# A change to a kernel

A Trainium2 kernel in raw Bass. Each change is traced through the code before it is run; then its result is given, and at the end why.

## The inputs

From the reference program:

~~~python
kernel_name = 'mk_prb_d2_jaxref_r8_1ff470'
~~~

The reference program's inputs, by name, type and shape:

~~~text
L0_attn_x: float32 [32, 256, 128]
L0_attn_Wq: float32 [128, 128]
L0_attn_bq: float32 [128]
L0_attn_Wk: float32 [128, 128]
L0_attn_bk: float32 [128]
L0_attn_Wv: float32 [128, 128]
L0_attn_bv: float32 [128]
L0_attn_Wo: float32 [128, 128]
L0_attn_bo: float32 [128]
L0_attn_g: float32 [16]
L0_attn_Wg1: float32 [64, 128]
L0_attn_bg1: float32 [64]
L0_attn_Wg2: float32 [16, 64]
L0_attn_bg2: float32 [16]
L0_ffn_Wr1: float32 [128, 32]
L0_ffn_br1: float32 [32]
L0_ffn_Wr2: float32 [32, 8]
L0_ffn_br2: float32 [8]
L0_ffn_Ws1: float32 [128, 512]
L0_ffn_bs1: float32 [512]
L0_ffn_Ws2: float32 [512, 128]
L0_ffn_bs2: float32 [128]
L0_ffn_We1: float32 [8, 128, 512]
L0_ffn_be1: float32 [8, 512]
L0_ffn_We2: float32 [8, 512, 128]
L0_ffn_be2: float32 [8, 128]
L1_attn_A_re: float32 [128, 64]
L1_attn_A_im: float32 [128, 64]
L1_attn_log_dt: float32 [128]
L1_attn_C_re: float32 [128, 64]
L1_attn_C_im: float32 [128, 64]
L1_attn_D: float32 [128]
L1_attn_W_out: float32 [128, 256]
L1_attn_b_out: float32 [256]
L1_attn_gamma: float32 [128]
L1_attn_beta: float32 [128]
L1_ffn_attn_nw: float32 [128]
L1_ffn_attn_nb: float32 [128]
L1_ffn_wg: float32 [128, 8]
L1_ffn_inter_w: float32 [8, 128, 512]
L1_ffn_inter_b: float32 [8, 512]
L1_ffn_output_w: float32 [8, 512, 128]
L1_ffn_output_b: float32 [8, 128]
L1_ffn_res_inter_w: float32 [128, 512]
L1_ffn_res_inter_b: float32 [512]
L1_ffn_res_output_w: float32 [512, 128]
L1_ffn_res_output_b: float32 [128]
L1_ffn_res_coef: float32 [128, 2]
~~~

## The kernel

This version passes the check below. Parts that the changes do not touch are left out, as marked.

~~~python
from contextlib import ExitStack, contextmanager
import numpy as np
import concourse.bass as bass
from concourse import mybir
F32 = mybir.dt.float32
F16 = mybir.dt.float16
ALU = mybir.AluOpType
ACT = mybir.ActivationFunctionType
AX = mybir.AxisListType
P = 128
B, T, D = 32, 256, 128
TOKENS = B * T
TILES = TOKENS // P
H, DK = 16, 8
HG = 64
E = 8
# ... lines 17 to 22 left out
GROUP = 4
GROUPS = TILES // GROUP
GN = GROUP * P
STACK = 4 * DK
VW = 32
PAIRS = H // 2
LOW = 16
CH = 16
KPAD = P + T
WCOLS = E + 2
LOT = 256
LOTS = (2 * TOKENS // LOT + E, TOKENS // LOT)
UNROLL = 4
BLANK = 8
# ... lines 37 to 42 left out
ROW = D + 4
# ... lines 44 to 48 left out
C_ID, C_TRI, C_JREV, C_LAG, C_MASK = 0, 128, 256, 264, 296
# ... lines 50 to 53 left out
R_BQKV, R_BOUT, R_GAMMA, R_BETA = 0, 384, 640, 768
R_BO = 896
R_END = R_BO + D
class Chain:
    def __init__(self, engine, sem, first=0):
        self.engine, self.sem, self.first, self.n = engine, sem, first, 0
# ... lines 60 to 74 left out
def wait_from(engine, sem, value):
    if isinstance(value, int) and value <= 0:
        return
    engine.wait_ge(sem, value)
def staggered(engine, steps, count=GROUPS, buffers=2):
# ... lines 80 to 92 left out
def build(nc, a, out):
    with ExitStack() as ctx:
        def sb(name, shape, dt=F32):
            return ctx.enter_context(nc.sbuf_tensor(name, shape, dt))
        ps = ctx.enter_context(nc.psum_tensor("ps", [P, 8, 512], F32))
        stream = sb("stream", [P, TILES, D])
        xT = sb("xT", [P, TOKENS])
        cst = sb("cst", [P, C_END])
        rows = sb("rows", [P, R_END])
        ident16 = sb("ident16", [P, P], F16)
# ... lines 103 to 114 left out
        ident = cst[:, C_ID:C_ID + P]
# ... lines 116 to 131 left out
        with ExitStack() as layer:
            m["hsum"] = layer.enter_context(nc.sbuf_tensor("hsum", [HG, B], F32))
            m["gate"] = layer.enter_context(nc.sbuf_tensor("gate", [P, B], F32))
# ... lines 135 to 145 left out
def load_all(nc, a, m):
    with nc.semaphore("loaded") as loaded, nc.Block() as block:
        @block.sync
        def _(sp):
            sp.dma_start(m["cst"][:, :], a["cst"]).then_inc(loaded, 16)
            sp.dma_start(m["rows"][:, :], a["rows"]).then_inc(loaded, 16)
# ... lines 152 to 155 left out
            dve.tensor_copy(m["ident16"][:, :], m["ident"])
            dve.memset(m["power"][:, :], -0.5)
def conv_kernel(nc, a, m):
    ps, cst, ident = m["ps"], m["cst"], m["ident"]
# ... lines 160 to 165 left out
    with ExitStack() as ctx:
        def sb(name, shape, dt=F32):
            return ctx.enter_context(nc.sbuf_tensor(name, shape, dt))
# ... lines 169 to 177 left out
        sem, block = ctx.enter_context(stage(nc, "k_",
            ("loaded", "dt", "args", "expo", "sine", "pair", "turned", "copied", "product", "taps",
                "zeroed", "cleaned", "blank", "numbered", "chain")))
# ... lines 181 to 190 left out
        def _(sp):
# ... lines 192 to 195 left out
            rows = BLANK * P
# ... lines 197 to 218 left out
        def _(act):
            act.wait_ge(sem["loaded"], 16)
            act.activation(dt1[:, :], log_dt, ACT.Exp).then_inc(sem["dt"], 1)
            act.wait_ge(sem["args"], 1)
            act.activation(decay[:, :, :], decay[:, :, :], ACT.Exp).then_inc(sem["expo"], 1)
# ... lines 224 to 226 left out
            for q in range(L2 // 4):
                act.wait_ge(sem["turned"], q + 1)
# ... lines 229 to 232 left out
            act.dma_start(m["kernel_dram"][:, T:KPAD], zero[:, :]).then_inc(m["kernel_stored"], 16)
# ... lines 234 to 236 left out
        def _(dve):
# ... lines 238 to 248 left out
            tt(decay[:, :, :], dre.unsqueeze(1).broadcast_to([P, L2, NS]), lag, ALU.mult).then_inc(sem["args"], 1)
# ... lines 250 to 307 left out
        def _(pe):
            pe.wait_ge(sem["pair"], 1)
            for q in range(L2 // 4):
# ... lines 311 to 315 left out
                ins.then_inc(sem["turned"], 1)
            pe.wait_ge(sem["copied"], L2 // 4)
            for g in range(LOW):
                bank = ps[:, 4 + g // 4, P * (g % 4):P * (g % 4) + P]
# ... lines 320 to 324 left out
def norm_and_router(nc, a, m):
    ps, stream, xT, ident = m["ps"], m["stream"], m["xT"], m["ident"]
    with ExitStack() as ctx:
        def sb(name, shape, dt=F32):
            return ctx.enter_context(nc.sbuf_tensor(name, shape, dt))
# ... lines 330 to 338 left out
        sem, block = ctx.enter_context(stage(nc, "n_",
            ("loaded", "ones", "kept", "xn_ready", "turned", "xT_ready", "hidden_ready", "relu_ready", "gelu_done",
                "logits_ready", "logits_copied", "stats", "moments", "raised", "rstd")))
# ... lines 342 to 359 left out
        def _(dve):
            dve.memset(hidden[R1:R1 + 1, :, :], 1.0).then_inc(sem["ones"], 1)
            def measure(g, u):
                moments(dve, sem, g, stream, g * GROUP, stats[:, u], mv[:, u], rstd[:, u], m["post"], EPS)
            def normalise(g, u):
                dve.wait_ge(sem["rstd"], g + 1)
                wait_from(dve, sem["turned"], g - 1)
                wait_from(dve, sem["kept"], g - 1)
                for k in range(GROUP):
                    ins = dve.tensor_scalar(xn[:, u, k, :], tile_of(stream, g * GROUP + k),
                                            mv[:, u, k, 0:1], rstd[:, u, k:k + 1], ALU.subtract, ALU.mult)
                ins.then_inc(sem["xn_ready"], 1)
# ... lines 372 to 379 left out
        def _(pe):
            pe.wait_ge(sem["loaded"], 48)
            pe.wait_ge(sem["ones"], 1)
            def turn(g, u):
# ... lines 384 to 387 left out
                ins.then_inc(sem["turned"], 1)
# ... lines 389 to 404 left out
        def _(act):
            act.wait_ge(sem["loaded"], 48)
            def take_xT(g, u):
                act.wait_ge(sem["turned"], g + 1)
                act.copy(xT[:, bass.ds(g * GN, GN)], ps[:, u, :]).then_inc(sem["xT_ready"], 1)
# ... lines 410 to 420 left out
def first_of(c, dve, mask, value, best, tmp, jrev):
    wide = lambda t: t.unsqueeze(2).broadcast_to([P, TILES, E])
# ... lines 423 to 427 left out
def softmax_parts(c, dve, act_done, args_ready, logits, top, z, total):
    wide = lambda t: t.unsqueeze(2).broadcast_to(list(z.shape))
    c.link(dve.tensor_reduce(top[:, :], logits, AX.X, ALU.max))
    dve.tensor_tensor(z[:, :, :], logits, wide(top[:, :]), ALU.subtract).then_inc(args_ready, 1)
# ... lines 432 to 435 left out
def top2(nc, a, m):
    ps, cst, weights = m["ps"], m["cst"], m["weights"]
    with ExitStack() as ctx:
        def sb(name, shape, dt=F32):
            return ctx.enter_context(nc.sbuf_tensor(name, shape, dt))
# ... lines 441 to 448 left out
        before = sb("before2", [P, E, TILES])
        lots = sb("lots", [P, 4, E])
        reached = sb("reached", [P, LOTS[0], E])
        sem, block = ctx.enter_context(stage(nc, "t_",
            ("loaded", "args", "expo", "gate", "gated", "mask", "counts", "chain")))
        jrev = cst[:, C_JREV:C_JREV + E].unsqueeze(1).broadcast_to([P, TILES, E])
# ... lines 455 to 459 left out
        def _(pe):
            pe.wait_ge(sem["loaded"], 32)
            pe.matmul(ps[:, 0, 0:B], wg2[:, :], m["hsum"][:, :], start=True, stop=True).then_inc(sem["gate"], 1)
            count(pe, m, sem, chosen, ones)
        @block.scalar
        def _(act):
            act.wait_ge(sem["loaded"], 32)
            act.wait_ge(sem["gate"], 1)
            act.activation(m["gate"][:, :], ps[:, 0, 0:B], ACT.Sigmoid, bias=gb[:, 0:1], scale=1.0 / T)
            act.activation(gs[:, :], gb[:, 1:2], ACT.Sigmoid).then_inc(sem["gated"], 1)
            act.wait_ge(sem["args"], 1)
            act.activation(z[:, :, :], z[:, :, :], ACT.Exp).then_inc(sem["expo"], 1)
            act.wait_ge(sem["args"], 2)
            act.activation(v[2][:, :], v[2][:, :], ACT.Exp, scale=0.5).then_inc(sem["expo"], 1)
        @block.vector
        def _(dve):
# ... lines 476 to 478 left out
            c.did(ts(m["gate"][:, :], m["gate"][:, :], gs[:, :], None, ALU.mult))
# ... lines 480 to 486 left out
            tt(v[2][:, :], v[1][:, :], v[0][:, :], ALU.subtract).then_inc(sem["args"], 1)
            dve.wait_ge(sem["expo"], 2)
            c.link(ts(v[3][:, :], v[2][:, :], 1.0, None, ALU.add))
            c.link(dve.reciprocal(v[3][:, :], v[3][:, :]))
            c.link(tt(v[2][:, :], v[2][:, :], v[3][:, :], ALU.mult))
            c.did(tt(m["rowbuf"][:, :, ROW_DW], v[3][:, :], v[2][:, :], ALU.subtract))
# ... lines 493 to 497 left out
            size, end, start, tmp = (lots[:, k, :] for k in range(4))
            c.link(ts(tmp, size, 1.0 / LOT, 0.5 - 0.5 / LOT, ALU.mult, ALU.add))
            c.link(ts(tmp, tmp, 1.5 * 2.0 ** 23, None, ALU.add))
            c.link(ts(tmp, tmp, -1.5 * 2.0 ** 23, None, ALU.add))
            c.link(dve.tensor_tensor_scan(end, ones[:, 0:E], tmp, 0.0, ALU.mult, ALU.add))
            c.link(tt(start, end, tmp, ALU.subtract))
            c.link(dve.scalar_tensor_tensor(place[:, :, :], start.unsqueeze(1).broadcast_to([P, TILES, E]),
                                            float(LOT), place[:, :, :], ALU.mult, ALU.add))
            for choice, mask in enumerate((mask1, mask2)):
                c.link(tt(z[:, :, :], mask[:, :, :], place[:, :, :], ALU.mult))
                c.link(dve.tensor_reduce(v[4][:, :], z[:, :, :], AX.X, ALU.add))
                c.link(dve.tensor_copy(m["slots"][:, choice, :], v[4][:, :]))
            n = LOTS[0]
            c.link(tt(reached[:, :, :], cst[:, C_COUNT:C_COUNT + n].unsqueeze(2).broadcast_to([P, n, E]),
                      end.unsqueeze(1).broadcast_to([P, n, E]), ALU.is_ge))
            c.link(dve.tensor_reduce(m["table"][:, :], reached[:, :, :], AX.X, ALU.add))
            c.link(ts(m["table"][:, :], m["table"][:, :], float(E - 1), None, ALU.min))
# ... lines 515 to 554 stand in the diff
            sp.dma_start(wo[:, :], a["wo"]).then_inc(sem["loaded"], 16)
            sp.dma_start(m["packs"][:, :, :], a["experts0"][:, 0:E, :]).then_inc(m["packs_loaded"], 16)
# ... lines 557 to 701 stand in the diff
                                  AX.X, ALU.add).then_inc(sem["summed"], 1)
            def roots(b):
                dve.wait_ge(sem["summed"], b + 1)
                inverse_roots(Chain(dve, sem["norms"], b * ROOT_STEPS), rn, guess, root)
            def unit(b):
                dve.tensor_tensor(sq[:, :, :].rearrange("p t (h d) -> p (t h) d", d=DK),
# ... lines 708 to 791 stand in the diff
    pe.matmul(m["ps"][:, 1, :], m["cst"][:, C_TRI:C_TRI + P], flat, start=True, stop=True)
    pe.matmul(m["ps"][:, 2, :], ones[:, :], flat, start=True, stop=True).then_inc(sem["counts"], 1)
def places(c, dve, ps, ones, before, place, total):
    totals = ps[:, 2, :].rearrange("p (t e) -> p e t", e=E)
    for e in range(E):
        ins = dve.tensor_tensor_scan(before[:, e, :], ones[:, 0:TILES], totals[:, e, :], 0.0, ALU.mult, ALU.add)
    c.link(ins)
    c.link(dve.tensor_copy(total, before[:, :, TILES - 1]))
    c.link(dve.tensor_tensor(before[:, :, :], before[:, :, :], totals, ALU.subtract))
    c.link(dve.tensor_tensor(place[:, :, :], ps[:, 1, :].rearrange("p (t e) -> p t e", e=E),
                             before[:, :, :].rearrange("p e t -> p t e"), ALU.add))
def scatter_tile(pool, m, layer, tile, choice):
    where = m["slots"][:, choice, tile:tile + 1]
    return pool.indirect_dma_start(m["slot_dram"][layer], bass.IndirectOffsetOnAxis(ap=where, axis=0),
                                   m["rowbuf"][:, tile, :], None)
def grouped(nc, a, m, layer):
    ps, ident = m["ps"], m["ident"]
    lots = LOTS[layer]
    act_func = (ACT.Silu, ACT.Gelu_apprx_tanh)[layer]
    HALVES = LOT // P
    with ExitStack() as ctx:
        def sb(name, shape, dt=F32):
            return ctx.enter_context(nc.sbuf_tensor(f"{name}_{layer}", shape, dt))
# ... lines 815 to 817 left out
        rows = sb("slot_rows", [P, UNROLL, HALVES, ROW])
        xs = sb("slot_x", [P, 2, LOT])
        hidden = sb("slot_h", [P, 2, KI, LOT])
        first = sb("first", [P, UNROLL, HALVES])
# ... lines 822 to 824 left out
        sem, block = ctx.enter_context(stage(nc, f"r{layer}_",
            ["loaded", "own_ready", "turned", "x_ready", "upped", "hidden_ready", "downed",
                "first_ready", "picked", "weight_ready", "biased", "y_ready", "y_seen", "y_free"]
               + [f"rows{j}" for j in range(UNROLL)] + [f"sent{j}" for j in range(UNROLL)]))
        slots = m["slot_dram"][layer][0:lots * LOT, :].rearrange("(t p j) d -> p t (j d)", p=P, j=HALVES)
        @block.sync
        def _(sp):
            sp.dma_start(nwb[:, :], a["nwb"]).then_inc(sem["loaded"], 16)
            with sp.Fori(0, lots // UNROLL) as i:
                for j in range(UNROLL):
                    sp.wait_ge(sem["downed"], i * UNROLL + j + 1)
                    sp.wait_ge(sem["weight_ready"], i * UNROLL + j + 1)
                    sp.dma_start(rows[:, j, :, :].rearrange("p h d -> p (h d)"),
                                 slots[:, bass.ds(i * UNROLL + j, 1), :].rearrange("p t d -> p (t d)"))\
                      .then_inc(sem[f"rows{j}"], 16)
# ... lines 840 to 842 left out
        def _(dve):
            def get_own(t, j):
                dve.wait_ge(sem["downed"], t + 1)
                e = dve.value_load(m["table_int"][0:1, bass.ds(t, 1)], min_val=0, max_val=E - 1)
                dve.tensor_copy(own[:, j, :], packs[:, bass.ds(e, 1), :].rearrange("p e n -> p (e n)"))\
                    .then_inc(sem["own_ready"], 1)
                dve.wait_ge(sem[f"rows{j}"], rows_loaded(t, j))
                dve.wait_ge(sem["y_free"], t + 1)
                dve.tensor_scalar(first[:, j, :], rows[:, j, :, ROW_E1], m["table"][:, bass.ds(t, 1)], None,
                                  ALU.is_equal).then_inc(sem["first_ready"], 1)
                dve.wait_ge(sem["first_ready"], t + 1)
                dve.scalar_tensor_tensor(where[:, j, :], first[:, j, :], -float(TOKENS), rows[:, j, :, ROW_ID],
                                         ALU.mult, ALU.add)
                dve.tensor_tensor(weight[:, j, :], first[:, j, :], rows[:, j, :, ROW_DW], ALU.mult)\
                    .then_inc(sem["picked"], 1)
                dve.wait_ge(sem["picked"], t + 1)
                dve.tensor_tensor(weight[:, j, :], weight[:, j, :], rows[:, j, :, ROW_W2], ALU.add)\
                    .then_inc(sem["weight_ready"], 1)
            def take_x(t, j):
                dve.wait_ge(sem["turned"], t + 1)
                dve.wait_ge(sem["upped"], (t + 1) * 2)
                x, xT = xs[:, j % 2, :], ps[:, 4 + j % 2, 0:LOT]
                if layer:
                    ins = dve.tensor_scalar(x, xT, nwb[:, 0:1], nwb[:, 1:2], ALU.mult, ALU.add)
                else:
                    ins = dve.tensor_copy(x, xT)
# ... lines 869 to 882 left out
            dve.wait_ge(sem["loaded"], 16)
# ... lines 884 to 901 left out
        def _(pe):
            pe.sem_inc(sem["downed"], UNROLL)
            pe.sem_inc(sem["upped"], 4)
            def turn(t, j):
                pe.wait_ge(sem[f"rows{j}"], rows_loaded(t, j))
# ... lines 907 to 909 left out
                ins.then_inc(sem["turned"], 1)
# ... lines 911 to 942 left out
def shared0_and_gate1(nc, a, m):
    ps, stream, xT, ident, z = m["ps"], m["stream"], m["xT"], m["ident"], m["xn"]
    pack = m["pack0"]
    BUFFERS = 2
    with ExitStack() as ctx:
        def sb(name, shape, dt=F32):
            return ctx.enter_context(nc.sbuf_tensor(name, shape, dt))
# ... lines 950 to 956 left out
        spread, roots = sb("spread_n", [P, 2, 2, GROUP]), sb("roots_n", [P, 2, 2, GROUP])
        offset = sb("offset_n", [P, 2, GROUP])
        xn = sb("xn_n", [P, 2, GROUP, D])
        sem, block = ctx.enter_context(stage(nc, "e0_",
            ("loaded", "upped", "hidden_ready", "downed", "bias_ready", "paired", "summed", "chain", "consumed",
                "raised", "roots", "offset", "xn_ready", "z_ready", "kept", "turned", "aT_ready", "logits", "taken")
            + tuple(f"routed{u}" for u in range(BUFFERS))))
# ... lines 964 to 977 left out
        def _(pool):
# ... lines 979 to 983 left out
            for g in range(GROUPS):
# ... lines 985 to 989 left out
                pool.tensor_tensor(roots[:, g % 2, :, :].rearrange("p c k -> p (c k)"),
                                   spread[:, g % 2, :, :].rearrange("p c k -> p (c k)"),
                                   m["power"][:, :], ALU.pow).then_inc(sem["roots"], 1)
        @block.tensor
        def _(pe):
# ... lines 995 to 1000 left out
            def make_out(g):
                pe.wait_ge(sem["hidden_ready"], (g + 1) * KI)
                if g >= 2:
                    pe.wait_ge(sem["summed"], g - 1)
# ... lines 1005 to 1010 left out
            def turn(g):
# ... lines 1012 to 1016 left out
                ins.then_inc(sem["turned"], 1)
            def make_logits(g):
# ... lines 1019 to 1021 left out
                for k in range(GROUP):
                    n = (E + 2) * k
                    first = g * GN + P * k
# ... lines 1025 to 1028 left out
            pe.wait_ge(sem["loaded"], 32)
# ... lines 1030 to 1041 left out
        def _(act):
# ... lines 1043 to 1049 left out
            def normalise(g):
                act.wait_ge(sem["offset"], g + 1)
                if g >= 2:
                    act.wait_ge(sem["kept"], g - 1)
                u = g % 2
                for k in range(GROUP):
                    ins = act.activation(xn[:, u, k, :], stream[:, g * GROUP + k, :], ACT.Identity,
                                         bias=offset[:, u, k:k + 1], scale=roots[:, u, 0, k:k + 1])
                ins.then_inc(sem["xn_ready"], 1)
# ... lines 1059 to 1065 left out
            def take_aT(g):
                act.wait_ge(sem["turned"], g + 1)
                act.activation(xT[:, columns(g)], ps[:, 6, :], ACT.Identity, bias=nwb[:, 1:2],
                               scale=nwb[:, 0:1]).then_inc(sem["aT_ready"], 1)
            act.wait_ge(m["pack0_loaded"], 16)
            activate(0, range(KI))
            act.wait_ge(sem["loaded"], 32)
# ... lines 1073 to 1083 left out
        def _(dve):
# ... lines 1085 to 1099 left out
            def add_and_measure(g):
                u = g % 2
                dve.wait_ge(sem["downed"], g + 1)
                tt(result[:, :, :], ps[:, 4 + u, :].rearrange("p (k d) -> p k d", d=D),
                   out_bias[:, :].unsqueeze(1).broadcast_to([P, GROUP, D]), ALU.add).then_inc(sem["summed"], 1)
                dve.wait_ge(sem["summed"], g + 1)
# ... lines 1106 to 1119 left out
                dve.wait_ge(sem["roots"], g + 1)
# ... lines 1121 to 1136 left out
def shared1(nc, a, m):
    ps, stream, xT, weights = m["ps"], m["stream"], m["xT"], m["weights"]
    with ExitStack() as ctx:
        def sb(name, shape, dt=F32):
            return ctx.enter_context(nc.sbuf_tensor(name, shape, dt))
# ... lines 1142 to 1144 left out
        sem, block = ctx.enter_context(stage(nc, "e1_",
            ("loaded", "upped", "hidden_ready", "downed", "summed", "added", "scattered")))
# ... lines 1147 to 1152 left out
        def _(pool):
            for t in range(TILES):
                pool.wait_ge(sem["hidden_ready"], t + 1)
                scatter_tile(pool, m, 1, t, 0).then_inc(sem["scattered"], 16)
            pool.wait_ge(sem["scattered"], 16 * TILES)
        @block.tensor
        def _(pe):
# ... lines 1160 to 1165 left out
            def make_out(g):
                pe.wait_ge(sem["hidden_ready"], (g + 1) * KI)
                if g >= 2:
                    pe.wait_ge(sem["summed"], g - 1)
# ... lines 1170 to 1175 left out
            pe.wait_ge(sem["loaded"], 16)
# ... lines 1177 to 1183 left out
            act.wait_ge(sem["loaded"], 16)
# ... lines 1185 to 1192 left out
        def _(dve):
            dve.wait_ge(sem["loaded"], 16)
            for g in range(GROUPS):
                dve.wait_ge(sem["downed"], g + 1)
                if g:
                    dve.wait_ge(sem["added"], g)
                dve.tensor_tensor(result[:, :, :], ps[:, 4 + g % 2, :].rearrange("p (k d) -> p k d", d=D),
                                  pack[:, P_OUT:PACK].unsqueeze(1).broadcast_to([P, GROUP, D]),
                                  ALU.add).then_inc(sem["summed"], 1)
                dve.wait_ge(sem["summed"], g + 1)
# ... lines 1203 to 1206 left out
                ins.then_inc(sem["added"], 1)
def add_routed(nc, m, out):
    stream = m["stream"]
    buffers = 4
    with ExitStack() as ctx:
        routed = ctx.enter_context(nc.sbuf_tensor("routed1", [P, buffers, GROUP, D], F32))
        sem, block = ctx.enter_context(stage(nc, "z_", ["added", "stored"] + [f"routed{u}" for u in range(buffers)]))
        y = m["y_dram"][1][0:TOKENS, :].rearrange("(t p) d -> p t d", p=P)
        @block.sync
        def _(sp):
            def load(g, u):
                wait_from(sp, sem["added"], g - buffers + 1)
                sp.dma_start(routed[:, u, :, :], y[:, bass.ds(g * GROUP, GROUP), :]).then_inc(sem[f"routed{u}"], 16)
            staggered(sp, [(load, 0)], GROUPS, buffers)
        @block.vector
        def _(dve):
            def add(g, u):
                dve.wait_ge(sem[f"routed{u}"], g * (16 // buffers) + (16 - 16 // buffers * u))
                tiles = stream[:, bass.ds(g * GROUP, GROUP), :]
                dve.tensor_tensor(tiles, tiles, routed[:, u, :, :], ALU.add).then_inc(sem["added"], 1)
            staggered(dve, [(add, 0)], GROUPS, buffers)
        @block.scalar
        def _(act):
            def store(g, u):
                act.wait_ge(sem["added"], g + 1)
                tiles = bass.ds(g * GROUP, GROUP)
                act.dma_start(out[:, tiles, :], stream[:, tiles, :]).then_inc(sem["stored"], 16)
# ... lines 1234 to 1239 left out
        ins = dve.bn_stats(stats[:, k, :], tile_of(source, first + k))
# ... lines 1241 to 1244 left out
        ins = dve.bn_aggr(mv[:, k, :], stats[:, k, :])
# ... lines 1246 to 1262 left out
def convolve(nc, a, m):
    ps, z, ident = m["ps"], m["xn"], m["ident"]
    y = m["y"][:, :].rearrange("p (t h) -> p t h", h=D)
    QUADS = CH // 4
    with ExitStack() as ctx:
# ... lines 1268 to 1270 left out
        sem, block = ctx.enter_context(stage(nc, "c_",
            ("loaded0", "loaded1", "xc_ready", "convolved", "yb_ready", "turned", "placed")))
# ... lines 1273 to 1292 left out
        def _(pe):
            pe.sem_inc(sem["convolved"], 2)
            pe.sem_inc(sem["turned"], 1)
            with pe.Fori(0, D // CH // 2) as i:
                for u in range(2):
# ... lines 1298 to 1301 left out
                    for k in range(QUADS):
                        bank = ps[:, 2 * u + k // 2, (k % 2) * T:(k % 2) * T + T]
# ... lines 1304 to 1317 left out
                    ins.then_inc(sem["turned"], 1)
# ... lines 1319 to 1325 left out
                    act.wait_ge(sem["turned"], q + 1)
# ... lines 1327 to 1332 left out
                dve.wait_ge(sem["turned"], q + 2)
# ... lines 1334 to 1337 left out
def glu_and_norm(nc, a, m):
    ps, stream, ident, rows = m["ps"], m["stream"], m["ident"], m["rows"]
    y = m["y"][:, :].rearrange("p (t h) -> p t h", h=D)
    with ExitStack() as ctx:
        def sb(name, shape, dt=F32):
            return ctx.enter_context(nc.sbuf_tensor(name, shape, dt))
# ... lines 1344 to 1349 left out
        sem, block = ctx.enter_context(stage(nc, "g_",
            ("loaded", "staged", "turned", "yT_ready", "projected", "biased", "tanh", "gated",
                "stats", "moments", "raised", "rstd",
                "normal", "shifted", "scaled", "scaled_seen", "added")))
        wide = lambda first, n: rows[:, first:first + n].unsqueeze(1).broadcast_to([P, GROUP, n])
# ... lines 1355 to 1364 left out
            def add(g, u):
                pool.wait_ge(sem["shifted"], g + 1)
                pool.wait_ge(sem["scaled"], g + 1)
                pool.sem_inc(sem["scaled_seen"], 1)
                tiles = stream[:, bass.ds(g * GROUP, GROUP), :]
                pool.tensor_tensor(tiles, tiles, z[:, u % 2, :, :], ALU.add).then_inc(sem["added"], 1)
            pool.sem_inc(sem["added"], 1)
            staggered(pool, [(root, 1), (add, 2), (shift, 0)], GROUPS, 4)
        @block.tensor
        def _(pe):
            pe.wait_ge(sem["loaded"], 16)
# ... lines 1376 to 1380 left out
                ins.then_inc(sem["turned"], 1)
            def project(g, u):
                pe.wait_ge(sem["yT_ready"], g + 1)
                wait_from(pe, sem["biased"], g - 1)
                for k in range(GROUP):
                    ins = pe.matmul(ps[:, 2 + 2 * (u % 2) + k // 2, (k % 2) * 2 * D:(k % 2) * 2 * D + 2 * D],
                                    yT[:, u % 2, P * k:P * k + P], w_out[:, :], start=True, stop=True)
                ins.then_inc(sem["projected"], 1)
            staggered(pe, [(turn, 0), (project, 1)], GROUPS, 4)
        @block.scalar
        def _(act):
            def fix(g, u):
                wait_from(act, sem["turned"], g - 1)
                act.copy(ys[:, u % 2, :, :], y[:, bass.ds(g * GROUP, GROUP), :]).then_inc(sem["staged"], 1)
            def take_yT(g, u):
                act.wait_ge(sem["turned"], g + 1)
                wait_from(act, sem["projected"], g - 1)
                act.activation(yT[:, u % 2, :], ps[:, u % 2, :], ACT.Gelu_apprx_tanh).then_inc(sem["yT_ready"], 1)
            def gate(g, u):
                act.wait_ge(sem["biased"], g + 1)
                act.activation(glu[:, u, :, D:2 * D], glu[:, u, :, D:2 * D], ACT.Tanh, scale=0.5)\
                   .then_inc(sem["tanh"], 1)
            staggered(act, [(fix, 0), (take_yT, 1), (gate, 2)], GROUPS, 4)
        @block.vector
        def _(dve):
            def add_bias(g, u):
                wait_from(dve, sem["scaled"], g - 3)
                dve.wait_ge(sem["projected"], g + 1)
# ... lines 1409 to 1419 left out
            def normalise(g, u):
                dve.wait_ge(sem["rstd"], g + 1)
                wait_from(dve, sem["added"], g)
                for k in range(GROUP):
                    ins = dve.tensor_scalar(z[:, u % 2, k, :], glu[:, u, k, 0:D], mv[:, u, k, 0:1],
                                            rstd[:, u, k:k + 1], ALU.subtract, ALU.mult)
                ins.then_inc(sem["normal"], 1)
            def scale(g, u):
                dve.wait_ge(sem["normal"], g + 1)
# ... lines 1429 to 1431 left out
def top1(nc, a, m):
    ps, cst, weights = m["ps"], m["cst"], m["weights"]
    with ExitStack() as ctx:
        def sb(name, shape, dt=F32):
            return ctx.enter_context(nc.sbuf_tensor(name, shape, dt))
        z, mask = sb("z4", [P, TILES, E]), sb("mask4", [P, TILES, E])
        place, before = sb("place", [P, TILES, E]), sb("before", [P, E, TILES])
# ... lines 1439 to 1444 left out
        sem, block = ctx.enter_context(stage(nc, "o_",
            ("args", "expo", "mask", "counts", "chain")))
        jrev = cst[:, C_JREV:C_JREV + E].unsqueeze(1).broadcast_to([P, TILES, E])
        wide = lambda t: t.unsqueeze(2).broadcast_to([P, TILES, E])
# ... lines 1449 to 1546 left out
~~~

## The check

Each version is built for the chip and then run in the instruction-level simulator with its race detector on. The run must end, and the outputs must be finite and agree with the reference within bounds. A version can fail by a data race, a semaphore race, a deadlock, NaN or inf, wrong values, a read of memory that it has not written, or a refusal by the build. The simulator fills memory that was never written with NaN and refuses most reads of bytes that still belong to an earlier tile.

## Change 1, to the kernel above

~~~diff
--- before.py
+++ after.py
@@ -515,40 +515,33 @@
             c.did(dve.tensor_copy(m["table_int"][:, :], m["table"][:, :]))
 def attention(nc, a, m):
     ps, stream, xT, ident, ident16 = m["ps"], m["stream"], m["xT"], m["ident"], m["ident16"]
+    QUADS = H // 4
+    OUT0, IN, PV, OUT1 = 4, 5, 6, 7
     with ExitStack() as ctx:
         def sb(name, shape, dt=F32):
             return ctx.enter_context(nc.sbuf_tensor(name, shape, dt))
         wqkv = sb("wqkv", [P, 3 * D])
         wo = sb("wo", [D, D])
-        xs = sb("xs", [P, 2, T])
         qk = sb("qk", [P, 2, 2 * D])
         sq = sb("sq", [P, 2, 2 * D])
         rn, guess, root = sb("rn", [P, 4 * H]), sb("guess", [P, 4 * H]), sb("root", [P, 4 * H])
         stack = [sb("q_stack", [P, 2 * H, 4, DK], F16), sb("k_stack", [P, 2 * H, 4, DK], F16)]
         stackT = [sb("q_stackT", [P, 2, 4, T], F16), sb("k_stackT", [P, 2, 4, T], F16)]
         vext = sb("vext", [P, 2, 2, H, VW])
-        probs = sb("probs", [P, 2, 2, 2, T])
+        probs = sb("probs", [P, 4, 2, 2, T])
         oT = sb("oT", [P, 4, T])
         rsum = sb("rsum", [P, 2, H])
         on = sb("on", [P, 2, D])
         onT = sb("onT", [P, T])
         sem, block = ctx.enter_context(stage(nc, "a_",
-            ("loaded", "v_zero", "v_ready", "xs_ready", "projected", "qkv_ready", "squared", "summed",
-                "norms", "highs", "normal", "turned", "stacked", "rsum", "stackT_ready", "scores", "probs", "pv", "oT_ready", "out_turned", "on_ready",
-                "on_turned", "onT_ready", "mixed", "added", "scattered")))
-        xb = ps[:, 4:6, :]
-        def take_stack(copy, which, par):
-            copy(stackT[which][:, par, :, :], xb[:, which, :].bitcast(F16).rearrange("p (g t) -> p g t", t=T))\
-                .then_inc(sem["stackT_ready"], 1)
-        def over_batches(engine, body):
-            body(0, 0)
-            with engine.Fori(0, B // 2 - 2) as i:
-                body(i * 2 + 1, 1)
-                body(i * 2 + 2, 0)
-            for b in range(B - 3, B):
-                body(b, b % 2)
-        def lacks(b, n):
-            return isinstance(b, int) and not 0 <= b + n < B
+            ("loaded", "v_zero", "v_ready", "qk_projected", "qk_ready", "v_projected", "v_taken", "squared", "summed",
+                "norms", "normal", "highs", "stacked", "q_turned", "k_turned", "q_taken", "k_taken", "scores",
+                "probs", "pv", "oT_ready", "out_turned", "rsum", "on_ready", "on_turned", "onT_ready", "mixed", "added",
+                "scattered")))
+        has = lambda b: 0 <= b < B
+        def over(body):
+            for b in range(-2, B + 1):
+                body(b)
         @block.sync
         def _(sp):
             sp.dma_start(wqkv[:, :], a["wqkv"]).then_inc(sem["loaded"], 16)
@@ -557,145 +550,182 @@
             sp.dma_start(m["pack0"][:, :], a["experts0"][:, E, :]).then_inc(m["pack0_loaded"], 16)
         @block.tensor
         def _(pe):
-            def project(b, par):
-                wait_from(pe, sem["stackT_ready"], 2 * b)
-                pe.wait_ge(sem["xs_ready"], b + 1)
+            def project_qk(b):
+                if has(b - 2):
+                    pe.wait_ge(sem["v_taken"], b - 1)
+                elif b:
+                    pe.wait_ge(sem["qk_ready"], b)
                 for t in range(2):
-                    ins = pe.matmul(xb[:, t, 0:3 * D], xs[:, par, P * t:P * t + P], wqkv[:, :], start=True, stop=True)
-                ins.then_inc(sem["projected"], 1)
-            def turn_stacks(b):
+                    first = b * T + P * t
+                    ins = pe.matmul(ps[:, IN, 2 * D * t:2 * D * t + 2 * D], xT[:, first:first + P],
+                                    wqkv[:, 0:2 * D], start=True, stop=True)
+                ins.then_inc(sem["qk_projected"], 1)
+            def project_v(b):
+                pe.wait_ge(sem["k_taken"], b + 1)
+                for t in range(2):
+                    first = b * T + P * t
+                    ins = pe.matmul(ps[:, IN, D * t:D * t + D], xT[:, first:first + P], wqkv[:, 2 * D:3 * D],
+                                    start=True, stop=True)
+                ins.then_inc(sem["v_projected"], 1)
+            def turn_stack(which):
+                bank = ps[:, IN, :].bitcast(F16)
+                for g in range(4):
+                    for t in range(2):
+                        ins = pe.transpose(bank[:, g * T + t * P:g * T + t * P + P],
+                                           stack[which][:, t * H + 4 * g:t * H + 4 * g + 4, :, :]
+                                           .rearrange("p h s d -> p (h s d)"), ident16[:, :])
+                return ins
+            def turn_q(b):
                 pe.wait_ge(sem["stacked"], b + 1)
-                wait_from(pe, sem["added"], b - 1)
-                for which in range(2):
-                    bank = xb[:, which, :].bitcast(F16)
-                    for g in range(4):
-                        for t in range(2):
-                            ins = pe.transpose(bank[:, g * T + t * P:g * T + t * P + P],
-                                               stack[which][:, t * H + 4 * g:t * H + 4 * g + 4, :, :]
-                                               .rearrange("p h s d -> p (h s d)"), ident16[:, :])
-                ins.then_inc(sem["turned"], 1)
-            def score(b, par, p):
+                pe.wait_ge(sem["qk_ready"], min(b + 2, B))
+                if has(b - 1):
+                    pe.wait_ge(sem["v_taken"], b)
+                turn_stack(0).then_inc(sem["q_turned"], 1)
+            def turn_k(b):
+                pe.wait_ge(sem["q_taken"], b + 1)
+                turn_stack(1).then_inc(sem["k_turned"], 1)
+            def score(b, p):
                 if p == 0:
-                    pe.wait_ge(sem["stackT_ready"], 2 * b + 2)
-                wait_from(pe, sem["probs"], b * PAIRS + p - 1)
+                    pe.wait_ge(sem["k_taken"], b + 1)
+                if b * PAIRS + p >= 2:
+                    pe.wait_ge(sem["probs"], b * PAIRS + p - 1)
                 for kt in range(2):
                     for j in range(2):
                         g, r = divmod(2 * p + j, 4)
                         rows = slice(32 * r, 32 * r + 32)
                         ins = pe.matmul(ps[:, 2 * (p % 2) + j, kt * T:kt * T + T],
-                                        stackT[1][rows, par, g, kt * P:kt * P + P],
-                                        stackT[0][rows, par, g, :], start=True, stop=True,
+                                        stackT[1][rows, b % 2, g, kt * P:kt * P + P],
+                                        stackT[0][rows, b % 2, g, :], start=True, stop=True,
                                         tile_position=(32 * r, 0))
                 ins.then_inc(sem["scores"], 1)
-            def weigh(b, par, p):
-                pe.wait_ge(sem["probs"], b * PAIRS + p + 1)
-                if p % 4 == 0:
-                    wait_from(pe, sem["oT_ready"], 2 * b - 1 + p // 4)
+            def weigh(b, g):
+                pe.wait_ge(sem["probs"], b * PAIRS + 2 * g + 2)
+                if g == 0:
+                    pe.wait_ge(sem["v_taken"], b + 1)
+                    if b:
+                        pe.wait_ge(sem["oT_ready"], 2 * b)
+                if g == 2:
+                    pe.wait_ge(sem["oT_ready"], 2 * b + 1)
                 for kt in range(2):
-                    for j in range(2):
-                        g, r = divmod(2 * p + j, 4)
-                        ins = pe.matmul(ps[32 * r:32 * r + 32, 6 + g // 2, (g % 2) * T:(g % 2) * T + T],
-                                        vext[:, par, kt, 2 * p + j, :], probs[:, p % 2, j, kt, :],
+                    for r in range(4):
+                        ins = pe.matmul(ps[32 * r:32 * r + 32, PV, (g % 2) * T:(g % 2) * T + T],
+                                        vext[:, b % 2, kt, 4 * g + r, :],
+                                        probs[:, (2 * g + r // 2) % 4, r % 2, kt, :],
                                         start=(kt == 0), stop=(kt == 1), tile_position=(0, 32 * r),
                                         skip_group_check=True)
                 ins.then_inc(sem["pv"], 1)
             def turn_out(b):
                 pe.wait_ge(sem["oT_ready"], 2 * b + 2)
-                if not lacks(b, 2):
-                    pe.wait_ge(sem["qkv_ready"], b + 3)
-                elif lacks(b, 1):
-                    pe.wait_ge(sem["added"], B - 1)
+                if b:
+                    pe.wait_ge(sem["added"], b)
                 for t in range(2):
                     for g in range(4):
-                        ins = pe.transpose(xb[:, t, P * g:P * g + P], oT[:, g, P * t:P * t + P], ident)
+                        ins = pe.transpose(ps[:, (OUT0, OUT1)[t], P * g:P * g + P], oT[:, g, P * t:P * t + P], ident)
                 ins.then_inc(sem["out_turned"], 1)
             def turn_normal(b):
                 pe.wait_ge(sem["on_ready"], b + 1)
                 for t in range(2):
-                    ins = pe.transpose(xb[:, 0, P * t:P * t + P], on[:, t, :], ident)
+                    ins = pe.transpose(ps[:, OUT0, P * t:P * t + P], on[:, t, :], ident)
                 ins.then_inc(sem["on_turned"], 1)
             def mix(b):
                 pe.wait_ge(sem["onT_ready"], b + 1)
                 for t in range(2):
-                    ins = pe.matmul(xb[:, 1, P * t:P * t + P], onT[:, P * t:P * t + P], wo[:, :],
+                    ins = pe.matmul(ps[:, OUT1, P * t:P * t + P], onT[:, P * t:P * t + P], wo[:, :],
                                     start=True, stop=True)
                 ins.then_inc(sem["mixed"], 1)
-            def body(b, par):
-                for p in range(PAIRS):
-                    if p + 1 < PAIRS:
-                        score(b, par, p + 1)
-                    if p == 0 and not lacks(b, -1):
-                        turn_out(b - 1)
-                    if p == 3 and not lacks(b, -1):
-                        turn_normal(b - 1)
-                    if p == 5 and not lacks(b, -1):
-                        mix(b - 1)
-                    if p == 7 and not lacks(b, 1):
-                        turn_stacks(b + 1)
-                    weigh(b, par, p)
-                if not lacks(b, 2):
-                    project(b + 2, par)
-                if not lacks(b, 1):
-                    score(b + 1, 1 - par, 0)
+            def body(b):
+                if has(b + 2):
+                    project_qk(b + 2)
+                if has(b):
+                    score(b, 2)
+                if has(b - 1):
+                    turn_out(b - 1)
+                if has(b):
+                    score(b, 3)
+                    weigh(b, 0)
+                    score(b, 4)
+                if has(b + 1):
+                    turn_q(b + 1)
+                if has(b):
+                    score(b, 5)
+                if has(b - 1):
+                    turn_normal(b - 1)
+                if has(b):
+                    weigh(b, 1)
+                    score(b, 6)
+                if has(b + 1):
+                    turn_k(b + 1)
+                if has(b):
+                    score(b, 7)
+                if has(b - 1):
+                    mix(b - 1)
+                if has(b):
+                    weigh(b, 2)
+                if has(b + 1):
+                    project_v(b + 1)
+                    score(b + 1, 0)
+                    score(b + 1, 1)
+                if has(b):
+                    weigh(b, 3)
             pe.wait_ge(sem["loaded"], 32)
             pe.wait_ge(sem["v_ready"], 1)
-            project(0, 0)
-            turn_stacks(0)
-            score(0, 0, 0)
-            project(1, 1)
-            over_batches(pe, body)
-            turn_out(B - 1)
-            turn_normal(B - 1)
-            mix(B - 1)
+            over(body)
         @block.scalar
         def _(act):
-            def slice_x(b, par):
-                wait_from(act, sem["projected"], b - 1)
-                act.copy(xs[:, par, :], xT[:, bass.ds(b * T, T)]).then_inc(sem["xs_ready"], 1)
-            def take_k(b, par):
-                act.wait_ge(sem["turned"], b + 1)
-                take_stack(act.copy, 1, par)
-            def body(b, par):
-                for p in range(PAIRS):
-                    if p == 4 and not lacks(b, 2):
-                        slice_x(b + 2, par)
-                    act.wait_ge(sem["scores"], b * PAIRS + p + 1)
-                    wait_from(act, sem["pv"], b * PAIRS + p - 1)
-                    act.activation(probs[:, p % 2, :, :, :].rearrange("p j k t -> p j (k t)"),
-                                   ps[:, 2 * (p % 2):2 * (p % 2) + 2, :], ACT.Exp,
-                                   scale=DK ** -0.5).then_inc(sem["probs"], 1)
-                if not lacks(b, 1):
-                    take_k(b + 1, 1 - par)
-            slice_x(0, 0)
-            slice_x(1, 1)
-            take_k(0, 0)
-            over_batches(act, body)
+            def exponent(b, p):
+                act.wait_ge(sem["scores"], b * PAIRS + p + 1)
+                if b * PAIRS + p >= 4:
+                    act.wait_ge(sem["pv"], b * QUADS + p // 2 - 1)
+                act.activation(probs[:, p % 4, :, :, :].rearrange("p j k t -> p j (k t)"),
+                               ps[:, 2 * (p % 2):2 * (p % 2) + 2, :], ACT.Exp,
+                               scale=DK ** -0.5).then_inc(sem["probs"], 1)
+            def take_k(b):
+                act.wait_ge(sem["k_turned"], b + 1)
+                act.copy(stackT[1][:, b % 2, :, :], ps[:, IN, :].bitcast(F16).rearrange("p (g t) -> p g t", t=T))\
+                   .then_inc(sem["k_taken"], 1)
+            def body(b):
+                if has(b):
+                    for p in range(7):
+                        exponent(b, p)
+                if has(b + 1):
+                    take_k(b + 1)
+                if has(b):
+                    exponent(b, 7)
+            over(body)
         @block.gpsimd
         def _(pool):
-            def scatter(b):
-                for t in range(2):
-                    for choice in range(2):
-                        wait_from(pool, sem["probs"], b * PAIRS + 2 * (2 * t + choice))
-                        scatter_tile(pool, m, 0, 2 * b + t, choice).then_inc(sem["scattered"], 16)
+            def scatter(b, n):
+                pool.wait_ge(sem["probs"], b * PAIRS + 2 * n + 1)
+                scatter_tile(pool, m, 0, 2 * b + n // 2, n % 2).then_inc(sem["scattered"], 16)
             for b in range(B):
-                scatter(b)
+                for n in range(4):
+                    scatter(b, n)
             pool.wait_ge(sem["scattered"], 16 * 2 * TILES)
         @block.vector
         def _(dve):
-            def take_qkv(b, par):
-                dve.wait_ge(sem["projected"], b + 1)
-                wait_from(dve, sem["pv"], (b - 1) * PAIRS)
-                rows = m["rows"]
+            rows = m["rows"]
+            def take_out(b, half):
+                dve.wait_ge(sem["pv"], b * QUADS + 2 * half + 2)
+                if b:
+                    dve.wait_ge(sem["out_turned"], b)
+                dve.tensor_copy(oT[:, 2 * half:2 * half + 2, :], ps[:, PV, :].rearrange(
+                    "p (g t) -> p g t", t=T)).then_inc(sem["oT_ready"], 1)
+            def take_qk(b):
+                dve.wait_ge(sem["qk_projected"], b + 1)
                 wide = rows[:, R_BQKV:R_BQKV + 2 * D].unsqueeze(1).broadcast_to([P, 2, 2 * D])
-                dve.tensor_tensor(qk[:, :, :], xb[:, :, 0:2 * D], wide, ALU.add)
-                for t in range(2):
-                    ins = dve.tensor_tensor(
-                        vext[:, par, t, :, 0:DK],
-                        xb[:, t, 2 * D:3 * D].rearrange("p (h d) -> p h d", d=DK),
-                        rows[:, R_BQKV + 2 * D:R_BQKV + 3 * D].rearrange("p (h d) -> p h d", d=DK), ALU.add)
-                ins.then_inc(sem["qkv_ready"], 1)
-            def norms(b):
-                dve.wait_ge(sem["qkv_ready"], b + 1)
+                dve.tensor_tensor(qk[:, :, :], ps[:, IN, :].rearrange("p (t n) -> p t n", t=2), wide, ALU.add)\
+                   .then_inc(sem["qk_ready"], 1)
+            def take_v(b):
+                dve.wait_ge(sem["v_projected"], b + 1)
+                if b >= 2:
+                    dve.wait_ge(sem["pv"], (b - 1) * QUADS)
+                wide = rows[:, R_BQKV + 2 * D:R_BQKV + 3 * D].rearrange("p (h d) -> p h d", d=DK)\
+                    .unsqueeze(1).broadcast_to([P, 2, H, DK])
+                dve.tensor_tensor(vext[:, b % 2, :, :, 0:DK],
+                                  ps[:, IN, 0:2 * D].rearrange("p (t h d) -> p t h d", t=2, d=DK), wide, ALU.add)\
+                   .then_inc(sem["v_taken"], 1)
+            def squares(b):
+                dve.wait_ge(sem["qk_ready"], b + 1)
                 dve.tensor_tensor(sq[:, :, :], qk[:, :, :], qk[:, :, :], ALU.mult).then_inc(sem["squared"], 1)
                 dve.wait_ge(sem["squared"], b + 1)
                 dve.tensor_reduce(rn[:, :], sq[:, :, :].rearrange("p t (h d) -> p (t h) d", d=DK),
@@ -708,84 +738,83 @@
                                   qk[:, :, :].rearrange("p t (h d) -> p (t h) d", d=DK),
                                   root[:, :].unsqueeze(2).broadcast_to([P, 4 * H, DK]),
                                   ALU.mult).then_inc(sem["normal"], 1)
-            def split(b):
+            def halves():
+                for which in range(2):
+                    high = (slice(0, 4, 2), slice(0, 4, 3))[which]
+                    low = (slice(1, 4, 2), slice(1, 3))[which]
+                    for t in range(2):
+                        wide = sq[:, t, D * which:D * which + D].rearrange("p (h d) -> p h d", d=DK)\
+                            .unsqueeze(2).broadcast_to([P, H, 2, DK])
+                        yield stack[which][:, t * H:t * H + H, :, :], high, low, wide
+            def cut_high(b):
                 dve.wait_ge(sem["normal"], b + 1)
-                wait_from(dve, sem["turned"], b)
-                highs = []
-                for which, high in ((0, slice(0, 4, 2)), (1, slice(0, 4, 3))):
-                    x3 = sq[:, :, :].rearrange("p t (w h d) -> p t w h d", w=2, d=DK)[:, :, which, :, :]
-                    for t in range(2):
-                        wide = x3[:, t].unsqueeze(2).broadcast_to([P, H, 2, DK])
-                        highs.append((which, high, t, wide))
-                for which, high, t, wide in highs:
-                    ins = dve.tensor_copy(stack[which][:, t * H:t * H + H, high, :], wide)
+                if b:
+                    dve.wait_ge(sem["k_turned"], b)
+                for s, high, low, wide in halves():
+                    ins = dve.tensor_copy(s[:, :, high, :], wide)
                 ins.then_inc(sem["highs"], 1)
+            def cut_low(b):
                 dve.wait_ge(sem["highs"], b + 1)
-                for which, high, t, wide in highs:
-                    low = slice(1, 4, 2) if which == 0 else slice(1, 3)
-                    s = stack[which][:, t * H:t * H + H, :, :]
-                    ins = dve.tensor_tensor(s[:, :, low, :], wide,
-                                            s[:, :, 0:1, :].broadcast_to([P, H, 2, DK]), ALU.subtract)
+                for s, high, low, wide in halves():
+                    ins = dve.tensor_tensor(s[:, :, low, :], wide, s[:, :, 0:1, :].broadcast_to([P, H, 2, DK]),
+                                            ALU.subtract)
                 ins.then_inc(sem["stacked"], 1)
-            def take_q(b, par):
-                dve.wait_ge(sem["turned"], b + 1)
-                take_stack(dve.tensor_copy, 0, par)
-            def take_out(b, half):
-                dve.wait_ge(sem["pv"], b * PAIRS + 4 * half + 4)
-                wait_from(dve, sem["out_turned"], b)
-                dve.tensor_copy(oT[:, 2 * half:2 * half + 2, :], ps[:, 6 + half, :].rearrange(
-                    "p (g t) -> p g t", t=T)).then_inc(sem["oT_ready"], 1)
+            def take_q(b):
+                dve.wait_ge(sem["q_turned"], b + 1)
+                dve.tensor_copy(stackT[0][:, b % 2, :, :],
+                                ps[:, IN, :].bitcast(F16).rearrange("p (g t) -> p g t", t=T))\
+                   .then_inc(sem["q_taken"], 1)
             def normalise(b):
                 dve.wait_ge(sem["out_turned"], b + 1)
-                o = xb[:, :, :].rearrange("p t (h e) -> p t h e", e=VW)
-                dve.reciprocal(rsum[:, :, :], o[:, :, :, DK]).then_inc(sem["rsum"], 1)
+                o = [ps[:, bank, :].rearrange("p (h e) -> p h e", e=VW) for bank in (OUT0, OUT1)]
+                for t in range(2):
+                    ins = dve.reciprocal(rsum[:, t, :], o[t][:, :, DK])
+                ins.then_inc(sem["rsum"], 1)
                 dve.wait_ge(sem["rsum"], b + 1)
                 for t in range(2):
-                    ins = dve.tensor_tensor(on[:, t, :].rearrange("p (h d) -> p h d", d=DK), o[:, t, :, 0:DK],
+                    ins = dve.tensor_tensor(on[:, t, :].rearrange("p (h d) -> p h d", d=DK), o[t][:, :, 0:DK],
                                             rsum[:, t, :].unsqueeze(2).broadcast_to([P, H, DK]), ALU.mult)
                 ins.then_inc(sem["on_ready"], 1)
             def gate(b):
                 dve.wait_ge(sem["on_turned"], b + 1)
-                dve.tensor_scalar(onT[:, :], xb[:, 0, 0:T], m["gate"][:, bass.ds(b, 1)], None, ALU.mult)\
+                dve.tensor_scalar(onT[:, :], ps[:, OUT0, 0:T], m["gate"][:, b:b + 1], None, ALU.mult)\
                    .then_inc(sem["onT_ready"], 1)
             def add(b):
                 dve.wait_ge(sem["mixed"], b + 1)
-                s = stream[:, bass.ds(2 * b, 2), :]
-                dve.tensor_tensor(s, s, xb[:, 1, 0:T].rearrange("p (t d) -> p t d", d=D), ALU.add)\
+                s = stream[:, 2 * b:2 * b + 2, :]
+                dve.tensor_tensor(s, s, ps[:, OUT1, 0:T].rearrange("p (t d) -> p t d", d=D), ALU.add)\
                    .then_inc(sem["added"], 1)
-            def body(b, par):
-                if not lacks(b, 1):
-                    take_qkv(b + 1, 1 - par)
-                    norms(b + 1)
-                if not lacks(b, -1):
+            def body(b):
+                if has(b - 1):
+                    take_out(b - 1, 1)
+                if has(b + 1):
+                    cut_low(b + 1)
+                if has(b + 2):
+                    take_qk(b + 2)
+                if has(b - 1):
                     normalise(b - 1)
-                if not lacks(b, 1):
-                    roots(b + 1)
-                if not lacks(b, -1):
+                if has(b + 2):
+                    squares(b + 2)
+                if has(b + 1):
+                    take_q(b + 1)
+                if has(b - 1):
                     gate(b - 1)
-                if not lacks(b, 1):
-                    unit(b + 1)
-                    split(b + 1)
-                if not lacks(b, -1):
+                if has(b):
+                    take_out(b, 0)
+                if has(b + 2):
+                    roots(b + 2)
+                if has(b - 1):
                     add(b - 1)
-                take_out(b, 0)
-                if not lacks(b, 1):
-                    take_q(b + 1, 1 - par)
-                take_out(b, 1)
+                if has(b + 1):
+                    take_v(b + 1)
+                if has(b + 2):
+                    unit(b + 2)
+                    cut_high(b + 2)
             dve.memset(vext[:, :, :, :, :], 0.0).then_inc(sem["v_zero"], 1)
             dve.wait_ge(sem["v_zero"], 1)
             dve.memset(vext[:, :, :, :, DK:DK + 1], 1.0).then_inc(sem["v_ready"], 1)
             dve.wait_ge(sem["v_ready"], 1)
-            take_qkv(0, 0)
-            norms(0)
-            roots(0)
-            unit(0)
-            split(0)
-            take_q(0, 0)
-            over_batches(dve, body)
-            normalise(B - 1)
-            gate(B - 1)
-            add(B - 1)
+            over(body)
 def count(pe, m, sem, chosen, ones):
     pe.wait_ge(sem["mask"], 1)
     flat = chosen[:, :, :].rearrange("p t e -> p (t e)")
~~~

### Trace

1. Hunks in order.
 - Header: constants QUADS=4, OUT0=4, IN=5, PV=6, OUT1=7. `xs` goes, and `probs` gets 4 slots. The semaphore list is rewritten, and `take_stack`, `over_batches` and `lacks` give way to `has` and `over` (b = -2..32).
 - PE: `project` splits into `project_qk` and `project_v`, and `turn_stacks` into `turn_q` and `turn_k`. `weigh` takes a quad into bank 6, and the out path moves to banks 4 and 7.
 - ACT: `exponent` uses slot p % 4, and `take_k` sits before exponent 7.
 - Pool: one scatter per n, with a new threshold.
 - DVE: `take_qk`, `take_v`, `squares`, `halves`, `cut_high`, `cut_low`, `take_q`, and a new body order.

2. Space. `probs` goes from 8192 to 16384 B per partition and `xs` frees 2048 B, so growth is 6144 B. The shapes of the resident packs and `y` are left out, so no total can be formed. Semaphores go from 26 to 29 in this stage, against the 256 on the core, of which some are reserved.

3. Is bank IN overwritten before its reader is done? PE order per body is `project_qk(b+2)`, `turn_q(b+1)`, `turn_k(b+1)`, `project_v(b+1)`.
 - `project_qk(2)` waits v_taken >= 1, the read of v(0). `project_qk(1)` waits qk_ready >= 1.
 - `turn_q(0)` waits qk_ready >= 2, the read of qk(1).
 - `turn_q(31)` waits qk_ready >= 32 and v_taken >= 31. No qk(32) exists, so the previous tenant is v(30), and v_taken >= 31 covers it.
 - `turn_k` waits q_taken, and `project_v` waits k_taken.
 Every write to bank 5 follows its last reader, so there is no collision with DVE or ACT.

4. Bank contents. qk uses columns 0-255 and 256-511, exactly 2 KiB. v uses 0-255. The transposes fill 1024 F16 values, 2048 B, in aligned even runs. Both projection matmuls are start and stop groups, so the second start clears bits but no data. `xT[:, first:first + P]` holds the tokens `xs` used to copy, and `take_v` pairs `wqkv` columns 2D..3D with the matching bias.

5. Scores. `score(b, p)` waits probs >= 8b+p-1, so the exponent two pairs back has read banks 2*(p%2) and the next one. `score(1,0)` waits 7 and `score(1,1)` waits 8. Is `stackT[0]` ready, since only k_taken is waited? `turn_k(b)` already waited q_taken >= b+1 on the same engine. For reuse, `take_q(b+1)` waits q_turned >= b+2; that transpose follows every score of b-1 on PE, and the Trainium skill states that matmuls start and complete in program order.

6. Probs slots. `exponent` at global pair 8b+p overwrites pair 8b+p-4, read by quad 4b+p//2-2, which needs pv = 4b+p//2-1; the wait is exactly that. First such case: p=4, b=0 waits pv >= 1. At b=1, p=0 the wait is 3, and slot 0 held pair 4 of batch 0, read by quad 2. `weigh` reads slot (2g+r//2)%4, half r%2, and vext head 4g+r, so pair and head agree. Its wait 8b+2g+2 covers both pairs.

7. PV bank. Quads 0 and 1 fill both halves of bank 6, then quads 2 and 3 do. Could quad 2 overwrite unread data? It waits oT_ready >= 2b+1, and quad 0 of the next batch waits for both halves. DVE increments in the order half 0, then half 1 at the next body's start, giving 2b+1 and 2b+2. Within a quad, each start clears the bits of its own 32-partition quadrant only. The four open groups lie in four quadrants, so kt=1 adds correctly. Quad 1's start clears bits, not quad 0's data.

8. vext. `take_v(b)` waits pv >= 4(b-1), the end of `weigh(b-2,3)`. `weigh(b,0)` waits v_taken >= b+1. The zero and one columns are ordered by `v_zero` and `v_ready`. The output, [P,2,H,DK], has three free dims, as do the stack writes [P,H,2,DK]; PSUM supplies only one input.

9. Out path. `turn_out(b)` waits added >= b, after gate and add of b-1 have read banks 4 and 7. `turn_normal` waits on_ready, issued after the last read of both banks. `mix` writes bank 7 only after onT_ready. `oT` is rewritten only after out_turned >= b, and `onT` after on_turned, which follows the previous mix on PE. `rsum` is written by two reciprocals, with the increment on the second, then waited for.

10. DVE scratch. `cut_low(b+1)` reads `sq` in the body after `cut_high`. Does `squares(b+2)` overwrite it too early? `take_qk(b+2)` lies between, and its completion is waited through qk_ready; the Trainium skill describes the Vector queue as strict FIFO, and that completion closes the overlap. `take_qk(b+2)` overwrites `qk` after `unit(b+1)`, whose `normal` increment was waited. `stack` reuse waits k_turned >= b, which also follows turn_q. High slots are 0,2 and 0,3, low slots 1,3 and 1,2: all four are written.

11. Deadlock, middle body b=5. PE needs v_taken 6 from DVE body 4, then exponents 0 and 1.
 - `turn_out(4)` needs oT_ready 10, DVE's first item, which needs pv 20 from PE's previous body.
 - `turn_q(6)` needs cut_low(6) and take_qk(7). Both come before DVE's `take_q(6)`, and normalise(4) between them needs only `turn_out(4)`, earlier on PE.
 - `turn_normal(4)` precedes `weigh(5,1)`; DVE's gate(4) precedes take_out(5,0), which waits pv 22.
 - `turn_k(6)` follows score 6, and ACT takes k after exponent 6, whose pv wait of 22 is met by weigh 1.
 - mix(4) precedes weigh 2, which needs oT_ready 11. DVE gives that before add(4).
 - project_v(6) needs k_taken 7; `score(6,1)` needs exponent 7, which needs score 7, already issued.
 - `take_v(6)` and cut_high(7) then proceed.
 No cycle appears.

12. Ends. Body -2 gives qk(0) with no wait. In body -1, `turn_q(0)` needs stacked 1 and qk_ready 2, both issued by DVE before `take_q(0)`; ACT's `take_k(0)` comes next. In body 32, DVE's `take_out(31,1)` waits pv 128, the final count, then turn_out(31), normalise, turn_normal, gate, mix and add alternate to the end.

13. Pool. Tile 2b+n//2 and choice n%2 cover 128 scatters; the largest threshold, 31*8+7 = 255, is below 256. The final wait is 2048. Each compute semaphore has one incrementing engine, and `scattered` and `loaded` are waited only at full totals.

14. The riskiest access is the shared bank 5, whose four tenants per batch have readers on two engines; `pe.wait_ge(sem["qk_ready"], min(b + 2, B))` with the `v_taken` wait closes it. Nothing found fails. The residual doubt is the 6 KiB of SBUF growth with no total available. The forecast is a pass.

Verdict before the run: it passes the check (chance of passing: 89 in 100).

### Result

The version passed the check. It also gave the right result on a Trainium2 chip.

## Why change 1 passed

A near version failed with a data race:

~~~text
PsumBankConflict: PSUM bank conflict (core 0): DVE READ(ps) and the earlier PE WRITE(ps) both use PSUM bank 5, partitions 0-31, and nothing orders them: the earlier instruction is PE instruction #231 and engine DVE is only synchronized with PE instructions through #229.
Prior Instruction I-1157 :  PE Matmult out=[dt.float32@ps_set+2816:[[4096, 128], [1, 256]]] in=[dt.float32@wqkv_set:[[384, 128], [1, 256]], dt.float32@xT_set+384:[[8192, 128], [1, 128]]] start_tensor_calc=True stop_tensor_calc=True tile_size=(128, 128) tile_position=(0, 0)  update:S[a_qk_projected]++1
[cut]
~~~

From that version to this one:

~~~diff
--- before.py
+++ after.py
@@ -554,4 +554,6 @@
                 if has(b - 2):
                     pe.wait_ge(sem["v_taken"], b - 1)
+                elif b:
+                    pe.wait_ge(sem["qk_ready"], b)
                 for t in range(2):
                     first = b * T + P * t
~~~

Bank 5 (`IN`) holds qk, q stack, k stack and v in turn, so each PE write must wait for the last reader. The weakest point is the prologue: `project_qk(1)` runs in body -1, straight after `project_qk(0)`, and has no `v_taken` wait because `has(-1)` is false. There `elif b:` with `pe.wait_ge(sem["qk_ready"], b)` makes PE wait for qk_ready >= 1, which `take_qk(0)` raises when its read is complete.

The near version lacks exactly those two lines. Its message names a matmul writing at `ps_set+2816`, which is 5 * 512 + 256: bank 5, t = 1. Its operand `xT_set+384` is 256 + 128, so b = 1. That is the second matmul of `project_qk(1)`, PE #231. DVE is synchronised only through #229. This fits the end of `project_qk(0)`, so the read is likely `take_qk(0)`; the message does not print it.

The rule, from the message and the PSUM skill page, is that two engines' accesses to one bank and quadrant must be ordered. Later `project_qk` calls wait on `v_taken`. `turn_q`, `turn_k` and `project_v` wait on the reader of the tenant before them.

The trace in hindsight. The forecast was right. Step 3 decided it: "`project_qk(1)` waits qk_ready >= 1" is the protection whose absence broke the near version.

Step 14 is false where it says the `min(b + 2, B)` line with the `v_taken` wait "closes it". Those waits protect `turn_q` and the `project_qk` calls from b = 2. `project_qk(1)` is protected only by `elif b:` and its `qk_ready` wait, as step 3 had said.

The other numbers recount correctly: 6144 B of growth, 26 to 29 semaphores, pv waits of 20, 22 and 128, and the largest scatter threshold of 255. The result settles step 2's open doubt about SBUF space. Steps 11 and 12 passed over `inverse_roots`, which `roots` calls and whose lines are not printed.

To carry over. When several tiles take turns in one PSUM bank under a software pipeline, check the first trips separately: for each write that skips the steady-state wait, find the wait that covers the previous tenant's reader.
